# Graph attention, gated feed-forward, relational convolution and mixture-of-experts over nodes

A Trainium2 kernel in raw Bass, and a series of changes to it. Each change is traced through the code, then its result is given.

The kernel holds 3125 node rows in `xa` as 25 tiles of 125 partitions and runs five engine programs that are ordered only by semaphores. Edges are sorted into columns, Pool gathers table rows into the 16 slots of `gath`, and one-hot matmuls sum them per destination tile, first for attention and then for the relations. In the mixture-of-experts stage Pool gathers 56 tiles of 128 rows into `gath`, Tensor transposes and multiplies them, and Pool scatters the results from `y_buf` to `y_nodes`, counted by 14 semaphores `y_put`. The combine stage then loads each tile's two expert rows from `y_nodes` into five pairs of `gath` slots, counted by `y_in[t % U5]`. Vector adds them to `xa` with the weights `coef` and counts each add in `combined`, which lets Sync reuse slots and lets Activation store finished sets to `out`.

## The inputs

The reference program's inputs, by name, type and shape:

~~~text
x: float32 [3125, 256]
src: int32 [53125]
dst: int32 [53125]
edge_type_4: int32 [53125]
L0_gnn_W: float32 [256, 256]
L0_gnn_a_l: float32 [1, 4, 64]
L0_gnn_a_r: float32 [1, 4, 64]
L0_ffn_attention_mask: float32 [8, 1, 1, 256]
L0_ffn_wr: float32 [256, 1]
L0_ffn_br: float32 [1]
L0_ffn_w1: float32 [256, 1024]
L0_ffn_b1: float32 [1024]
L0_ffn_w2: float32 [1024, 256]
L0_ffn_b2: float32 [256]
L1_gnn_self_W: float32 [256, 256]
L1_gnn_self_b: float32 [256]
L1_gnn_rel_W: float32 [4, 256, 256]
L1_ffn_router_w: float32 [8, 256]
L1_ffn_w1: float32 [8, 256, 256]
L1_ffn_b1: float32 [8, 256]
L1_ffn_w2: float32 [8, 256, 256]
L1_ffn_b2: float32 [8, 256]
~~~

## The kernel

This version passes the check below. Parts that the changes do not touch are left out, as marked.

~~~python
from contextlib import ExitStack
import concourse.bass as bass
from concourse import mybir
ALU = mybir.AluOpType
ACT = mybir.ActivationFunctionType
AX = mybir.AxisListType.X
F32 = mybir.dt.float32
F16 = mybir.dt.float16
BF16 = mybir.dt.bfloat16
I32 = mybir.dt.int32
U16 = mybir.dt.uint16
ENG = mybir.EngineType
RMAX = bass.bass_isa.ReduceOp.max
N = 3125
E = 53125
D = 256
NP = 125
NT = N // NP
EC = E // NP
HEADS = 4
HD = D // HEADS
REL = 4
HID = 4 * D
HC = HID // 128
EXP = 8
TOPK = 1561
EPS = 1e-5
SLOPE = 0.2
PAIR = 256
PAIRS = (E + NT * (PAIR - 1)) // PAIR
COLS = 2 * PAIRS
GRP = 8
GROUPS = COLS // GRP
QUADS = GRP // 2
RING = 2 * GRP
TURNS = GROUPS // 2
SORT_N = 17
SORT_STEPS = EC // SORT_N
CHUNKS = ((0, 5), (5, 9), (9, 13), (13, 17))
BY_ACT, BY_DVE = 12, 14
AW = 260
U5 = 5
SETS = NT // U5
SPLIT = ((0, 375), (375, 250))
BIG = 12582912.0
LOW = 2048
MOE_TILES = (2 * N + EXP * 127) // 128
MOE_BODY = 14
MOE_HALF = MOE_BODY // 2
MOE_TURNS = MOE_TILES // MOE_BODY
W1B = 2 * D + D + 2
KTH = 32
assert GROUPS * GRP == COLS and TURNS * 2 == GROUPS and SORT_STEPS * SORT_N == EC
assert MOE_TURNS * MOE_BODY == MOE_TILES and 2 * SORT_STEPS < GROUPS
class Steps:
    def __init__(self):
        self.n = 0
    def up(self):
        self.n += 1
        return 1
class Floor:
    def __init__(self, nc, at):
        self.nc, self.at = nc, at
    def tile(self, name, shape, dt=F32):
        size = 2 if dt in (F16, BF16) else 4
        for n in shape[1:]:
            size *= n
        t = self.nc.alloc_sbuf_tensor_at(name, list(shape), dt, offset=self.at)
        self.at += (size + 31) // 32 * 32
        assert self.at <= 229344, (name, self.at)
        return t
def build(nc, x, src, dst, etype, W, a_l, a_r, wr, br, w1, b1, w2, b2,
          self_W, self_b, rel_W, router, mw1, mb1, mw2, mb2, out):
    ctx = ExitStack()
    sem = lambda name: ctx.enter_context(nc.semaphore(name))
    sems = lambda name, n: [sem(f"{name}_{k}") for k in range(n)]
    ps = ctx.enter_context(nc.psum_tensor("ps", [128, 8, 512], F32))
    h_tab = nc.dram_tensor("h_tab", [N, AW], F32, kind="Internal").ap()
    y_tab = nc.dram_tensor("y_tab", [REL * N, D], F32, kind="Internal").ap()
    w_tab = nc.dram_tensor("w_tab", [N], F32, kind="Internal").ap()
    xn_tab = nc.dram_tensor("xn_tab", [N, D], F32, kind="Internal").ap()
    y_nodes = nc.dram_tensor("y_nodes", [2 * N + MOE_TILES * 128, D], F32, kind="Internal").ap()
    base = Floor(nc, 16512)
    ident, ones, before, upto, lower, iota_n = (base.tile(n, [128, 128]) for n in ("ident", "ones", "before", "upto", "lower", "iota_n"))
    iota_c, iota_r = base.tile("iota_c", [128, COLS], F16), base.tile("iota_r", [128, 128], F16)
    zeros_e = base.tile("zeros_e", [128, EC], F16)
    xa = base.tile("xa", [NP, NT, D])
    acc = base.tile("acc", [NP, NT * AW])
    acc3 = acc[:, :].rearrange("p (t c) -> p t c", c=AW)
    gath = base.tile("gath", [128, RING, AW])
    hot = base.tile("hot", [128, RING, NP])
    stats = base.tile("stats", [NP, NT, 6])
    first_root = base.tile("first_root", [1, 1])
    mean, var, tmp25, rstd, nmr = (base.tile(n, [NP, NT]) for n in ("mean", "var", "tmp25", "rstd", "nmr"))
    xs = base.tile("xs", [NP, U5, D])
    xt = base.tile("xt", [128, U5, 2, NP])
    local = {g: base.tile(f"local_{g}", [128, COLS]) for g in "ab"}
    index = {g: base.tile(f"index_{g}", [128, COLS], I32) for g in "ab"}
    acc_at = {g: base.tile(f"acc_at_{g}", [1, PAIRS], I32) for g in "ab"}
    hl_at = {g: base.tile(f"hl_at_{g}", [1, PAIRS], I32) for g in "ab"}
    hl_parts = base.tile("hl_parts", [NP, NT * 3 * HEADS], BF16)
    gmax = base.tile("gmax", [128, HEADS])
    keys = {g: base.tile(f"key_{g}", [NP, EC], I32) for g in "ab"}
    type_i = base.tile("type_i", [NP, EC], I32)
    low = Floor(nc, base.at)
    w_cat = low.tile("w_cat", [128, 2, 264])
    w_t = low.tile("w_t", [128, 2, D])
    a_bd = low.tile("a_bd", [128, 2, 8])
    hbuf = low.tile("hbuf", [NP, U5, AW])
    hrl = low.tile("hrl", [128, NT, 2 * HEADS])
    hl_r = low.tile("hl_r", [NP, NT, HEADS])
    gm = low.tile("gm", [128, HEADS])
    plan = {g: low.tile(f"plan_{g}", [NP, 4, EC]) for g in "ab"}
    cnt, offs = (low.tile(n, [NP, NT]) for n in ("cnt", "offs"))
    tot = low.tile("tot", [NT, 4])
    starts = low.tile("starts", [NT, NT])
    reach = low.tile("reach", [NT, PAIRS])
    pair_tile = low.tile("pair_tile", [1, PAIRS])
    key_f, tile_f, pos, tmp_e, oth_f = (low.tile(n, [NP, EC]) for n in ("key_f", "tile_f", "pos", "tmp_e", "oth_f"))
    in_tile = low.tile("in_tile", [NP, NT, EC], F16)
    hi_s = low.tile("hi_s", [128, COLS])
    hot_c = low.tile("hot_c", [NP, SORT_N, COLS], F16)
    hot_r = low.tile("hot_r", [NP, SORT_N, 128], F16)
    pay = low.tile("pay", [NP, 2, SORT_N, 128], F16)
    hot_t = low.tile("hot_t", [NP, 2, GRP, 128], BF16)
    hle = low.tile("hle", [128, 2, GRP * HEADS])
    score = low.tile("score", [128, 2, 2, GRP * HEADS])
    expo = low.tile("expo", [128, 2, GRP * HEADS])
    mid = Floor(nc, base.at)
    wide = mid.tile("wide", [128, NT * D])
    self_s = mid.tile("self_s", [128, 2, D])
    sb_s = mid.tile("sb_s", [NP, D])
    moe_at = mid.at
    rel_s = mid.tile("rel_s", [128, 2, REL, D])
    ybuf_at = mid.at
    hid = mid.tile("hid", [128, HC, U5 * NP])
    w1_s = mid.tile("w1_s", [128, 2, HID])
    w2_s = mid.tile("w2_s", [128, HC, D])
    b1_s = mid.tile("b1_s", [128, HC])
    b2_s, wr_s = mid.tile("b2_s", [NP, D]), mid.tile("wr_s", [NP, D])
    br_s = mid.tile("br_s", [NP, 1])
    w_turned = mid.tile("w_turned", [NT, NP])
    w_dot, w_col, gate = (mid.tile(n, [NP, NT]) for n in ("w_dot", "w_col", "gate"))
    w_all = mid.tile("w_all", [NP, N])
    junk_d = mid.tile("junk_d", [NP, D])
    above = mid.tile("above", [NP, NT, 3])
    junk = mid.tile("junk", [NP, N], BF16)
    same = mid.tile("same", [NP, NP])
    dinv = mid.tile("dinv", [NP, NT, HEADS])
    xn_t = wide[:, 0:2 * N].rearrange("p (k n) -> p k n", k=2)
    xb = wide[0:NP, :].rearrange("p (t d) -> p t d", d=D)
    ybuf = Floor(nc, ybuf_at).tile("ybuf", [NP, U5, REL, D])
    end = Floor(nc, moe_at)
    w1b = end.tile("w1b", [128, EXP, W1B])
    mw2_s = end.tile("mw2_s", [128, EXP * 2 * D])
    r_s = end.tile("r_s", [EXP, D])
    r_t = end.tile("r_t", [128, 2, EXP])
    logit, prob, comb, sel, place, top, order = (
        end.tile(n, [NP, NT, EXP]) for n in ("logit", "prob", "comb", "sel", "place", "top", "order"))
    s1, s2 = (end.tile(n, [NP, NT]) for n in ("s1", "s2"))
    tile_id, row_id = end.tile("tile_id", [NP, 2, NT]), end.tile("row_id", [NP, 1])
    node_f, kth, empty, dump, dest_f = (end.tile(n, [128, MOE_TILES]) for n in ("node_f", "kth", "empty", "dump", "dest_f"))
    dest_i, node_i = (end.tile(n, [128, MOE_TILES], I32) for n in ("dest_i", "node_i"))
    cnt_e, offs_e = (end.tile(n, [NP, EXP]) for n in ("cnt_e", "offs_e"))
    tot_e = end.tile("tot_e", [EXP, 3])
    starts_e = end.tile("starts_e", [EXP, EXP])
    reach_e = end.tile("reach_e", [EXP, MOE_TILES])
    tile_e = end.tile("tile_e", [1, MOE_TILES])
    at_w1, at_w2 = (end.tile(n, [1, MOE_TILES], I32) for n in ("at_w1", "at_w2"))
    slot, slot_row, slot_col, coef = (end.tile(n, [NP, 2, NT]) for n in ("slot", "slot_row", "slot_col", "coef"))
    w1_now = end.tile("w1_now", [128, 2, 2, D])
    y_buf = end.tile("y_buf", [128, MOE_BODY, D])
    free = hot[:, :, :].rearrange("p s n -> p (s n)")
    x_t, hid_e = (free[:, j * 512:(j + 1) * 512].rearrange("p (b k n) -> p b k n", b=2, k=2) for j in range(2))
    hot_er = acc[:, 0:NT * 128].bitcast(F16).rearrange("p (j r) -> p j r", r=128)
    hot_ec = wide[0:NP, 0:2 * NT * MOE_TILES].bitcast(F16).rearrange("p (k t v c) -> p k t v c", k=2, v=2, c=MOE_TILES)
    w1_flat = w1b[:, :, :].rearrange("p e n -> p (e n)")
    vector_step, scalar_step, pool_step = sem("vector_step"), sem("scalar_step"), sem("pool_step")
# ... lines 179 to 186 left out
    w_turned_p, w_turned_a, wa_made, wa_copied = (sem(n) for n in ("w_turned_p", "w_turned_a", "wa_made", "wa_copied"))
    x_normed, x_turned, xt_copied = sem("x_normed"), sem("x_turned"), sem("xt_copied")
    h_made, h_copied, rows_stored = sem("h_made"), sem("h_copied"), sems("rows_stored", U5)
    rows_hot = {g: sem(f"rows_hot_{g}") for g in "ab"}
    cols_hot = {g: sem(f"cols_hot_{g}") for g in "ab"}
    weighed = {g: sem(f"payloads_weighed_{g}") for g in "ab"}
    moved = {g: sem(f"columns_moved_{g}") for g in "ab"}
    paid, sort_closed = sem("payloads_by_pool"), sem("sort_closed")
    parts_ready, gm_ready = sem("hl_parts_ready"), sem("gm_ready")
    s_gath = sems("gathered", RING)
    hot_ready, hot_turned, hot_copied = sem("hot_ready"), sem("hot_turned"), sem("hot_copied")
    picked, pick_summed, scored, exp_done = sem("picked"), sem("pick_summed"), sem("scored"), sem("exp_done")
    rows_weighed = sem("rows_weighed")
    summed = {g: sem(f"pairs_summed_{g}") for g in "ab"}
    added = {g: sem(f"pairs_added_{g}") for g in "ab"}
    acc_normed, x1_made, x_added, dotted = sem("acc_normed"), sem("x1_made"), sem("x_added"), sem("dotted")
    wcol_ready, wcol_turned, wrow_ready, w_stored, wall_in = (
        sem(n) for n in ("wcol_ready", "wcol_turned", "wrow_ready", "w_stored", "wall_in"))
    up_made, gelu_done, down_made, ffn_copied, x2_made = (sem(n) for n in ("up_made", "gelu_done", "down_made", "ffn_copied", "x2_made"))
    y_made, y_copied = sem("y_made"), sem("y_copied")
    rel_hot, self_made, self_added = sem("rel_hot"), sem("self_made"), sem("self_added")
    rs_turned, rt_copied = sem("rs_turned"), sem("rt_copied")
    third_summed, third_relu, x3_made = sem("third_summed"), sem("third_relu"), sem("x3_made")
    logit_made, logit_copied, logit_ready, prob_exp = (sem(n) for n in ("logit_made", "logit_copied", "logit_ready", "prob_exp"))
    routed, route_made = sem("routed"), sem("route_made")
    er_col, er_tile, er_row, er_hot, nodes_made = (sem(n) for n in ("er_col", "er_tile", "er_row", "er_hot", "nodes_made"))
    moe_ready = sem("moe_ready")
    turned, first_done, second_done, gelu_e, rows_in, staged, y_done = (
        sem(n) for n in ("turned", "first_done", "second_done", "gelu_e", "rows_in", "staged", "y_done"))
    y_put = sems("y_put", MOE_BODY)
    y_in, combined, out_stored = sems("y_in", U5), sem("combined"), sem("out_stored")
    ring = lambda k: (k % 2) * GRP
    matrix = lambda m: m.rearrange("(k p) n -> p k n", p=128)
    flat = lambda tile, t: tile[:, t, :]
    acc_cols = lambda t, n: acc[:, t * AW:t * AW + n]
    rows3 = lambda tile: tile.rearrange("p (s h) -> p s h", h=HEADS)
    b8 = lambda tile: tile[:, :].unsqueeze(2).to_broadcast([NP, NT, EXP])
    spread = lambda v, n: v.unsqueeze(len(v.shape)).to_broadcast([*v.shape, n])
    TURN = {"h": 0, "ffn": NT, "rel": 2 * NT, "self": 3 * NT, "moe": 4 * NT}
    def offsets(engine, table, at, n, top_value):
        return nc.values_load_multi_w_load_instructions(
            table[0:1, at:at + n], engines=[engine], min_val=0, max_val=top_value,
            skip_runtime_bounds_check_because="the tile or expert is the minimum of a count and the last one")[1]
    def setup_pool(p):
        p.memset(ones[:, :], 1.0).then_inc(pool_step, pn.up())
        p.wait_ge(pool_step, pn.n)
        for tile, op, cm in ((ident, ALU.is_equal, -1), (before, ALU.is_gt, -1), (upto, ALU.is_ge, -1), (lower, ALU.is_gt, 1)):
            p.affine_select(tile[:, :], ones[:, :], pattern=[[-cm, 128]], compare_op=op, fill=0.0, base=0, channel_multiplier=cm)
        for tile, n in ((iota_c, COLS), (iota_r, 128), (iota_n, 128)):
            p.iota(tile[:, :], [[1, n]], base=0, channel_multiplier=0, allow_small_or_imprecise_dtypes=True)
        p.memset(zeros_e[:, :], 0.0).then_inc(pool_ready, 1)
        p.memset(pos[:, :], 0.0).then_inc(pool_ready, 1)
        p.memset(a_bd[:, :, :], 0.0).then_inc(pool_ready, 1)
        p.memset(hrl[:, :, :], -3.0e38).then_inc(pool_ready, 1)
        p.memset(acc[:, :], 0.0).then_inc(pool_ready, 1)
    def setup_sync(s):
        ev = lambda v: v.rearrange("(p c) -> p c", c=EC)
        s.dma_start(keys["a"][:, :], ev(src)).then_inc(src_in, 16)
        s.dma_start(keys["b"][:, :], ev(dst)).then_inc(dst_in, 16)
        s.dma_start(type_i[:, :], ev(etype)).then_inc(typ_in, 16)
        s.dma_start(w_cat[:, :, 0:D], matrix(W)).then_inc(w_in, 16)
        s.wait_ge(pool_ready, ABD)
        for h in range(HEADS):
            for k, a in ((0, a_r), (4, a_l)):
                s.dma_start(a_bd[(h % 2) * HD:(h % 2 + 1) * HD, h // 2, k + h:k + h + 1],
                            a[0, h, :].rearrange("(d o) -> d o", o=1)).then_inc(a_in, 16)
        s.dma_start(xa[:, :, :], x.rearrange("(t p) d -> p t d", p=NP)).then_inc(x_in, 16)
    def count_tiles(v, g):
        v.tensor_copy(key_f[:, :], keys[g][:, :]).then_inc(vector_step, vn.up())
        v.wait_ge(vector_step, vn.n)
        v.tensor_scalar(tile_f[:, :], key_f[:, :], 1.0 / NP, -(NP - 1) / 2 / NP, ALU.mult, ALU.add).then_inc(vector_step, vn.up())
        v.wait_ge(vector_step, vn.n)
        v.tensor_scalar(tile_f[:, :], tile_f[:, :], BIG, BIG, ALU.add, ALU.subtract).then_inc(vector_step, vn.up())
        v.wait_ge(vector_step, vn.n)
        for q in range(NT):
            ins = v.tensor_scalar(in_tile[:, q, :], tile_f[:, :], float(q), None, ALU.is_equal, ALU.add, accum_out=cnt[:, q:q + 1])
        ins.then_inc(counted, 1)
# ... lines 264 to 281 left out
    def tile_starts_tensor(t, n):
        t.wait_ge(counted, 3 * n + 1)
        t.matmul(ps[0:NT, 4, 0:1], cnt[:, :], ones[0:NP, 0:1], start=True, stop=True).then_inc(starts_made, 1)
        t.wait_ge(counted, 3 * n + 2)
        t.matmul(ps[0:NT, 4, 8:9], upto[0:NT, 0:NT], tot[:, 1:2], start=True, stop=True).then_inc(starts_made, 1)
        t.matmul(ps[0:NP, 7, 0:NT], before[0:NP, 0:NP], cnt[:, :], start=True, stop=False)
        t.matmul(ps[0:NP, 7, 0:NT], ones[0:NT, 0:NP], starts[:, :], start=False, stop=True).then_inc(starts_made, 1)
        t.wait_ge(counted, 3 * n + 3)
        t.matmul(ps[0:1, 4, 0:PAIRS], ones[0:NT, 0:1], reach[:, :], start=True, stop=True).then_inc(starts_made, 1)
# ... lines 291 to 327 left out
    def norm_factors_scalar(a, n):
        a.activation(first_root[:, :], ones[0:1, 0:1], ACT.Sqrt)
        a.wait_ge(var_ready, n)
        a.activation(tmp25[:, :], var[:, :], ACT.Sqrt).then_inc(root_done, 1)
    def h_scalar(a):
# ... lines 333 to 338 left out
        for step in range(NT + 2):
            t = step
            if t < NT:
                if t >= U5:
                    a.wait_ge(x_turned, t - U5 + 1)
                a.activation(xs[:, t % U5, :], flat(xa, t), ACT.Identity, bias=nmr[:, t:t + 1], scale=rstd[:, t:t + 1]).then_inc(x_normed, 1)
            t = step - 1
            if 0 <= t < NT:
# ... lines 347 to 390 left out
    def h_sync(s):
        for t in range(NT):
            s.wait_ge(h_copied, t + 1)
            s.dma_start(h_tab[t * NP:(t + 1) * NP, :], hbuf[:, t % U5, :]).then_inc(rows_stored[t % U5], 16)
    def rows_hot_step(v, g, i, c):
        lo, hi = CHUNKS[c]
        per = 3 if g == "a" else 4
        n = min(hi, BY_ACT) - lo if g == "a" else hi - lo
        if n <= 0:
            return
        if i:
            v.wait_ge(weighed[g], per * (i - 1) + c + 1)
        at = i * SORT_N + lo
        v.tensor_tensor(hot_r[:, lo:lo + n, :], iota_r[0:NP, :].unsqueeze(1).to_broadcast([NP, n, 128]),
                        plan[g][:, 0, at:at + n].unsqueeze(2).to_broadcast([NP, n, 128]), ALU.is_equal).then_inc(rows_hot[g], 1)
    def col_hot_step(v, g, i, c, j):
        lo, hi = CHUNKS[c]
        if j == lo and i:
            v.wait_ge(moved[g], 4 * (i - 1) + c + 1)
        at = i * SORT_N + j
        ins = v.tensor_scalar(hot_c[:, j, :], iota_c[0:NP, :], plan[g][:, 1, at:at + 1], None, ALU.is_equal)
        if g == "a" and BY_ACT <= j < BY_DVE:
            for k in range(2):
                ins = v.tensor_scalar(pay[:, k, j, :], iota_r[0:NP, :], plan[g][:, 0, at:at + 1], plan[g][:, 2 + k, at:at + 1],
                                      ALU.is_equal, ALU.mult)
        if j == hi - 1:
            ins.then_inc(cols_hot[g], 1)
    def hot_steps(v, g, i, c):
        rows_hot_step(v, g, i, c)
        if g == "b" or c < 3:
            yield
        for j in range(*CHUNKS[c]):
            col_hot_step(v, g, i, c, j)
            yield
# ... lines 425 to 450 left out
    def open_sort(t):
        for k in range(2):
            t.matmul(ps[:, 6 + k, 0:COLS], zeros_e[0:NP, 0:128], iota_c[0:NP, :], start=True, stop=False, skip_group_check=True)
    def close_sort(t):
        for k in range(2):
            ins = t.matmul(ps[:, 6 + k, 0:COLS], zeros_e[0:NP, 0:128], iota_c[0:NP, :], start=False, stop=True, skip_group_check=True)
        ins.then_inc(sort_closed, 1)
    def unpack(v, g, n):
        v.wait_ge(sort_closed, n)
        v.tensor_scalar(hi_s[:, :], ps[:, 6, 0:COLS], 1.0 / 128, -(NP / 2) / 128, ALU.mult, ALU.add).then_inc(vector_step, vn.up())
        v.wait_ge(vector_step, vn.n)
        v.tensor_scalar(hi_s[:, :], hi_s[:, :], BIG, BIG, ALU.add, ALU.subtract).then_inc(vector_step, vn.up())
        v.wait_ge(vector_step, vn.n)
        v.scalar_tensor_tensor(index[g][:, :], hi_s[:, :], float(LOW), ps[:, 7, 0:COLS], ALU.mult, ALU.add)
        v.scalar_tensor_tensor(local[g][:, :], hi_s[:, :], -128.0, ps[:, 6, 0:COLS], ALU.mult, ALU.add).then_inc(vector_step, vn.up())
        v.wait_ge(vector_step, vn.n)
        v.tensor_scalar(local[g][:, :], local[g][:, :], -1.0, None, ALU.add).then_inc(slots_ready, 1)
    def sort_a_pool(p):
        p.wait_ge(planned, 1)
        for i in range(SORT_STEPS):
            if i:
                p.wait_ge(moved["a"], 4 * i)
            for j in range(BY_DVE, SORT_N):
                at = i * SORT_N + j
                for k in range(2):
                    ins = p.tensor_scalar(pay[:, k, j, :], iota_r[0:NP, :], plan["a"][:, 0, at:at + 1], plan["a"][:, 2 + k, at:at + 1],
                                          ALU.is_equal, ALU.mult)
                ins.then_inc(paid, 1)
# ... lines 479 to 520 left out
    def front_scalar(a):
        a.wait_ge(pool_ready, CONSTS)
        norm_factors_scalar(a, 1)
        h_scalar(a)
        a.wait_ge(planned, 1)
        for i in range(SORT_STEPS):
            for c in range(4):
                weigh_step(a, "a", i, c)
    def front_tensor(t):
        t.wait_ge(pool_ready, CONSTS)
        tile_starts_tensor(t, 0)
        h_tensor(t)
        tile_starts_tensor(t, 1)
        t.wait_ge(planned, 2)
        open_sort(t)
        for i in range(SORT_STEPS):
            for c in range(4):
                move_step(t, "a", i, c)
        close_sort(t)
    def gather_group(p, k, table, width, g, turn):
        for half in range(2):
            if turn >= 2:
                p.wait_ge(summed[g], QUADS * (turn - 2) + 2 * (half + 1))
            for s in range(half * 4, half * 4 + 4):
                col = k * GRP + s
                p.indirect_dma_start(gath[:, ring(k) + s, 0:width], None, table,
                                     bass.IndirectOffsetOnAxis(ap=index[g][:, col:col + 1], axis=0)
                                     ).then_inc(s_gath[ring(k) + s], 16)
    def attention_pool(p):
        p.wait_ge(gm_ready, 1)
        p.partition_all_reduce(gmax[:, :], gm[:, :], 128, RMAX).then_inc(pool_ready, 1)
        p.wait_ge(slots_ready, 1)
        for u in range(U5):
            p.wait_ge(rows_stored[u], 16 * SETS)
        for k in range(GROUPS):
            gather_group(p, k, h_tab, AW, "a", k)
    def one_hots(v, k, g, ready):
        if k >= 2:
            v.wait_ge(summed[g], QUADS * (k - 1))
        at = local[g][:, k * GRP:(k + 1) * GRP]
        v.tensor_tensor(hot[:, ring(k):ring(k) + GRP, :], iota_n[:, 0:NP].unsqueeze(1).to_broadcast([128, GRP, NP]),
                        at.unsqueeze(2).to_broadcast([128, GRP, NP]), ALU.is_equal).then_inc(ready, 1)
    def add_pair(v, g, q, offset, width):
        v.wait_ge(summed[g], q + 1)
        if q:
            v.wait_ge(added[g], q)
        at = acc[:, bass.ds(offset, width)]
        v.tensor_tensor(at, at, ps[0:NP, 4 + q % 2, 0:width], ALU.add).then_inc(added[g], 1)
    def sum_pair(t, g, k, j, width):
        q = QUADS * k + j
        if q >= 2:
            t.wait_ge(added[g], q - 1)
        for e in range(2):
            s = ring(k) + 2 * j + e
            ins = t.matmul(ps[0:NP, 4 + q % 2, 0:width], hot[:, s, :], gath[:, s, 0:width], start=(e == 0), stop=(e == 1))
        ins.then_inc(summed[g], 1)
    def attention_vector(v):
# ... lines 578 to 580 left out
        for k in range(GROUPS + 1):
# ... lines 582 to 585 left out
            if late >= 0:
# ... lines 587 to 592 left out
                for s in range(lo, lo + GRP):
                    v.wait_ge(s_gath[s], 16 * (late // 2 + 1))
                v.tensor_tensor(rows3(score[:, g, 0, :]), rows3(hle[:, g, :]), gath[:, lo:lo + GRP, D:AW], ALU.add).then_inc(vector_step, vn.up())
                next(first, None)
                v.wait_ge(vector_step, vn.n)
# ... lines 598 to 625 left out
    def attention_scalar(a):
        for k in range(GROUPS + 1):
            late, lo = k - 1, ring(k - 1)
            if late >= 0:
                a.wait_ge(scored, late + 1)
                a.activation(gath[:, lo:lo + GRP, D:AW], rows3(expo[:, late % 2, :]), ACT.Exp).then_inc(exp_done, 1)
            if k < GROUPS:
                for half in range(2):
# ... lines 634 to 692 left out
    def ffn_pool(p):
        for i in range(SETS):
            at = slice(i * U5, (i + 1) * U5)
            p.wait_ge(acc_normed, i + 1)
            p.tensor_tensor(xa[:, at, :], xa[:, at, :], acc3[:, at, 0:D], ALU.add).then_inc(x1_made, 1)
        for t in range(NT):
            p.wait_ge(x_normed, TURN["ffn"] + t + 1)
            p.tensor_tensor(flat(xa, t), flat(xa, t), xs[:, t % U5, :], ALU.add).then_inc(x_added, 1)
    def ffn_vector(v):
        v.wait_ge(added["a"], PAIRS)
# ... lines 703 to 720 left out
        for step in range(NT + 1):
            t = step
            if t < NT:
                if t >= U5:
                    v.wait_ge(x_turned, TURN["ffn"] + t - U5 + 1)
                    v.wait_ge(x_added, t - U5 + 1)
                    v.wait_ge(dotted, t - U5 + 1)
                v.tensor_scalar(xs[:, t % U5, :], flat(xa, t), rstd[:, t:t + 1], nmr[:, t:t + 1], ALU.mult, ALU.add).then_inc(x_normed, 1)
            t = step - 1
            if t >= 0:
# ... lines 731 to 761 left out
        for i in range(SETS):
            for t in range(i * U5, (i + 1) * U5):
                v.wait_ge(ffn_copied, t + 1)
                v.scalar_tensor_tensor(flat(xa, t), acc_cols(t, D), gate[:, t:t + 1], flat(xa, t), ALU.mult, ALU.add).then_inc(x2_made, 1)
            for t in range(i * U5, (i + 1) * U5):
                v.wait_ge(x2_made, t + 1)
# ... lines 768 to 788 left out
    def turn_tile(t_eng, t, stage):
        t_eng.wait_ge(x_normed, TURN[stage] + t + 1)
        if t >= 2:
            t_eng.wait_ge(xt_copied, TURN[stage] + t - 1)
        for k in range(2):
            ins = t_eng.transpose(ps[:, t % 2, k * NP:(k + 1) * NP], xs[:, t % U5, k * 128:(k + 1) * 128], ident[0:NP, 0:NP])
        ins.then_inc(x_turned, 1)
# ... lines 796 to 824 left out
    def norm_tile(v, t, stage):
        if t >= U5:
            v.wait_ge(x_turned, TURN[stage] + t - U5 + 1)
        v.tensor_scalar(xs[:, t % U5, :], flat(xa, t), rstd[:, t:t + 1], nmr[:, t:t + 1], ALU.mult, ALU.add).then_inc(x_normed, 1)
    def table_vector(v):
        for t in range(NT):
            norm_tile(v, t, "rel")
    def table_pool(p):
        p.wait_ge(x2_made, NT)
        p.memset(acc[:, :], 0.0).then_inc(pool_ready, 1)
        p.memset(gath[:, :, D:AW], 1.0).then_inc(pool_ready, 1)
    def table_tensor(t_eng):
        t_eng.wait_ge(rel_in, 16 * 6)
# ... lines 838 to 852 left out
    def table_scalar(a):
        for step in range(NT + 1):
# ... lines 855 to 861 left out
            if t >= 0:
                b = 2 + 2 * (t % 2)
                a.wait_ge(y_made, t + 1)
                if t >= U5:
                    a.wait_ge(rows_stored[t % U5], 16 * (SETS + t // U5))
                a.copy(ybuf[:, t % U5, :, :].rearrange("p (a r) d -> p a (r d)", a=2), ps[0:NP, b:b + 2, :]).then_inc(y_copied, 1)
    def table_sync(s):
        y_rows = y_tab.rearrange("(r n) d -> n r d", r=REL)
        for t in range(NT):
            s.wait_ge(y_copied, t + 1)
            s.dma_start(y_rows[t * NP:(t + 1) * NP, :, :], ybuf[:, t % U5, :, :]).then_inc(rows_stored[t % U5], 16)
    def relation_sync(s):
        bcast = lambda row, k: row.rearrange("(o d) -> o d", o=1).to_broadcast([k, row.shape[0]])
        for u in range(U5):
            s.wait_ge(rows_stored[u], 16 * 2 * SETS)
        s.dma_start(r_s[:, :], router).then_inc(moe_in, 16)
        for e in range(EXP):
# ... lines 879 to 884 left out
    MOE_IN = 16 * (1 + 3 * EXP + 2)
    def relation_pool(p):
        for u in range(U5):
            p.wait_ge(rows_stored[u], 16 * 2 * SETS)
        p.wait_ge(slots_ready, 2)
        for k in range(GROUPS):
            gather_group(p, k, y_tab, D, "b", k)
    def relation_vector(v):
# ... lines 893 to 895 left out
        for i in range(TURNS):
# ... lines 897 to 899 left out
            if i < NT:
                v.wait_ge(x_turned, TURN["self"] + i)
                v.tensor_scalar(xs[:, 0, :], flat(xa, i), rstd[:, i:i + 1], nmr[:, i:i + 1], ALU.mult, ALU.add).then_inc(x_normed, 1)
            for j in range(QUADS):
                add_pair(v, "b", 2 * QUADS * i + j, at[j], D + 1)
            if i < NT:
                v.wait_ge(self_made, i + 1)
                v.tensor_tensor(flat(xb, i), ps[0:NP, 1, 0:D], sb_s[:, :], ALU.add).then_inc(self_added, 1)
            for j in range(QUADS, 2 * QUADS):
                add_pair(v, "b", 2 * QUADS * i + j, at[j], D + 1)
    def relation_scalar(a):
        for i in range(NT):
            a.wait_ge(x_turned, TURN["self"] + i + 1)
            if i:
                a.wait_ge(self_made, i)
            a.copy(xt[:, 0, :, :], ps[:, 0, 0:2 * NP].rearrange("p (k n) -> p k n", k=2)).then_inc(xt_copied, 1)
# ... lines 916 to 938 left out
    def route_pool(p):
# ... lines 940 to 943 left out
        for t in range(NT):
            p.wait_ge(third_relu, t + 1)
            p.tensor_tensor(flat(xa, t), flat(xa, t), flat(xb, t), ALU.add).then_inc(x3_made, 1)
        for t in range(NT):
            p.wait_ge(x_normed, TURN["moe"] + t + 1)
            p.tensor_tensor(flat(xa, t), flat(xa, t), xs[:, t % U5, :], ALU.add).then_inc(x_added, 1)
        for k in range(2):
            p.wait_ge(er_col, k + 1)
            p.tensor_tensor(hot_ec[:, k, :, 1, :], hot_ec[:, k, :, 0, :], spread(tile_id[:, k, :], MOE_TILES), ALU.mult).then_inc(er_tile, 1)
    def route_scalar(a):
        a.wait_ge(rs_turned, 1)
        a.copy(r_t[:, :, :], ps[:, 0, 0:2 * EXP].rearrange("p (k e) -> p k e", k=2)).then_inc(rt_copied, 1)
        for t in range(NT):
            a.wait_ge(third_summed, t + 1)
            a.activation(flat(xb, t), flat(xb, t), ACT.Relu).then_inc(third_relu, 1)
        norm_factors_scalar(a, 4)
        for step in range(NT + 1):
# ... lines 961 to 975 left out
    def route_tensor(t_eng):
# ... lines 977 to 999 left out
        t_eng.wait_ge(routed, 3)
        t_eng.matmul(ps[0:1, 4, 0:MOE_TILES], ones[0:EXP, 0:1], reach_e[:, :], start=True, stop=True).then_inc(route_made, 1)
        for k in range(2):
            t_eng.wait_ge(er_hot, k + 1)
            t_eng.wait_ge(er_row, k + 1)
            for t in range(NT):
                ins = t_eng.matmul(ps[:, 6, 0:2 * MOE_TILES], hot_er[:, k * NT + t, :], hot_ec[:, k, t, :, :].rearrange("p v c -> p (v c)"),
                                   start=(k == 0 and t == 0), stop=(k == 1 and t == NT - 1))
        ins.then_inc(nodes_made, 1)
    def route_sync(s):
        s.wait_ge(norm_ready, 4)
        for u in range(U5):
            s.dma_start(y_nodes[u:u + 1, 0:16], xs[0:1, u, 0:16]).then_inc(rows_stored[u], 16)
        for t in range(NT):
            s.wait_ge(x_normed, TURN["moe"] + t + 1)
            s.dma_start(xn_tab[t * NP:(t + 1) * NP, :], xs[:, t % U5, :]).then_inc(rows_stored[t % U5], 16)
    def route_vector(v):
# ... lines 1017 to 1022 left out
        for step in range(NT + U5):
            t = step
            if t < NT:
                v.scalar_tensor_tensor(flat(xb, t), acc_cols(t, D), s2[:, t:t + 1], flat(xb, t), ALU.mult, ALU.add).then_inc(third_summed, 1)
            t = step - U5
            if t >= 0:
# ... lines 1029 to 1034 left out
        for t in range(NT):
            if t >= U5:
                v.wait_ge(x_added, NT + t - U5 + 1)
            v.wait_ge(rows_stored[t % U5], 16 * (2 * SETS + 1 + t // U5))
            norm_tile(v, t, "moe")
        v.wait_ge(logit_copied, NT)
# ... lines 1041 to 1086 left out
        v.wait_ge(vector_step, vn.n)
        v.tensor_scalar(reach_e[:, :], iota_c[0:EXP, 0:MOE_TILES], tot_e[:, 2:3], None, ALU.is_ge).then_inc(routed, 1)
        v.wait_ge(route_made, 3)
        v.tensor_scalar(offs_e[:, :], ps[0:NP, 7, 0:EXP], -1.0, None, ALU.add).then_inc(vector_step, vn.up())
# ... lines 1091 to 1094 left out
        v.wait_ge(route_made, 4)
        v.tensor_scalar(tile_e[:, :], ps[0:1, 4, 0:MOE_TILES], float(EXP - 1), None, ALU.min).then_inc(vector_step, vn.up())
        v.wait_ge(vector_step, vn.n)
        v.tensor_scalar(at_w1[:, :], tile_e[:, :], float(W1B), None, ALU.mult)
# ... lines 1099 to 1112 left out
        for k in range(2):
            v.tensor_tensor(hot_ec[:, k, :, 0, :], iota_r[0:NP, 0:MOE_TILES].unsqueeze(1).to_broadcast([NP, NT, MOE_TILES]),
                            spread(slot_col[:, k, :], MOE_TILES), ALU.is_equal).then_inc(er_col, 1)
        for k in range(2):
            v.tensor_tensor(hot_er[:, k * NT:(k + 1) * NT, :], iota_r[0:NP, :].unsqueeze(1).to_broadcast([NP, NT, 128]),
# ... lines 1118 to 1121 left out
        v.wait_ge(vector_step, vn.n)
        v.tensor_reduce(coef[:, 1, :], sel[:, :, :], AX, ALU.add)
        v.tensor_tensor(comb[:, :, :], comb[:, :, :], sel[:, :, :], ALU.subtract).then_inc(vector_step, vn.up())
        v.wait_ge(vector_step, vn.n)
        v.tensor_reduce(coef[:, 0, :], comb[:, :, :], AX, ALU.add)
        v.wait_ge(nodes_made, 1)
        tiles, rows = ps[:, 6, MOE_TILES:2 * MOE_TILES], ps[:, 6, 0:MOE_TILES]
        v.tensor_scalar(kth[:, :], tiles, float(KTH), None, ALU.is_ge).then_inc(vector_step, vn.up())
        v.wait_ge(vector_step, vn.n)
        v.scalar_tensor_tensor(node_f[:, :], kth[:, :], -float(KTH), tiles, ALU.mult, ALU.add).then_inc(vector_step, vn.up())
        v.wait_ge(vector_step, vn.n)
        v.scalar_tensor_tensor(node_f[:, :], node_f[:, :], float(NP), rows, ALU.mult, ALU.add).then_inc(vector_step, vn.up())
# ... lines 1134 to 1142 left out
    def moe_pool(p):
        p.wait_ge(moe_ready, 1)
        for u in range(U5):
            p.wait_ge(rows_stored[u], 16 * (3 * SETS + 1))
        def gather_x(u):
            if u >= MOE_BODY:
                p.wait_ge(turned, u - MOE_BODY + 1)
            p.indirect_dma_start(gath[:, u % MOE_BODY, 0:D], None, xn_tab,
                                 bass.IndirectOffsetOnAxis(ap=node_i[:, u:u + 1], axis=0)).then_inc(s_gath[u % MOE_BODY], 16)
        for u in range(MOE_BODY):
            gather_x(u)
        for u in range(MOE_TILES):
            p.wait_ge(y_done, u + 1)
            p.indirect_dma_start(y_nodes, bass.IndirectOffsetOnAxis(ap=dest_i[:, u:u + 1], axis=0),
                                 y_buf[:, u % MOE_BODY, :], None).then_inc(y_put[u % MOE_BODY], 16)
            if u + MOE_BODY < MOE_TILES:
                gather_x(u + MOE_BODY)
    def moe_gathered(u):
        uses = 2 * TURNS + u // MOE_BODY + 1
        return 16 * uses
    def moe_tensor(t):
        t.wait_ge(moe_ready, 1)
        for step in range(MOE_TILES + 2):
            u = step
            if u < MOE_TILES:
                t.wait_ge(s_gath[u % MOE_BODY], moe_gathered(u))
                if u >= 2:
                    t.wait_ge(rows_in, u - 1)
                for k in range(2):
                    ins = t.transpose(ps[:, u % 2, k * 128:(k + 1) * 128], gath[:, u % MOE_BODY, k * 128:(k + 1) * 128], ident[:, :])
                ins.then_inc(turned, 1)
            u = step - 1
            if 0 <= u < MOE_TILES:
                t.wait_ge(rows_in, u + 1)
                t.wait_ge(staged, u + 1)
# ... lines 1178 to 1195 left out
    def moe_vector(v):
        v.wait_ge(moe_in, MOE_IN)
        at = {}
        for step in range(MOE_TILES + 2):
            u = step
            if u < MOE_TILES:
                if u % MOE_BODY == 0:
                    at[u // MOE_BODY] = offsets(ENG.DVE, at_w1, u, MOE_BODY, (EXP - 1) * W1B)
                if u >= 2:
                    v.wait_ge(first_done, u - 1)
                w1_at = at[u // MOE_BODY][u % MOE_BODY]
                v.tensor_copy(w1_now[:, u % 2, :, :].rearrange("p k n -> p (k n)"), w1_flat[:, bass.ds(w1_at, 2 * D)]).then_inc(staged, 1)
                v.wait_ge(turned, u + 1)
                v.tensor_copy(x_t[:, u % 2, :, :].rearrange("p k n -> p (k n)"), ps[:, u % 2, 0:256]).then_inc(rows_in, 1)
            u = step - 2
            if u >= 0:
                v.wait_ge(second_done, u + 1)
                if u >= MOE_BODY:
                    v.wait_ge(y_put[u % MOE_BODY], 16 * (u // MOE_BODY))
                w1_at = at[u // MOE_BODY][u % MOE_BODY]
                v.tensor_tensor(y_buf[:, u % MOE_BODY, :], ps[:, 4 + u % 2, 0:D], w1_flat[:, bass.ds(w1_at + 2 * D, D)], ALU.add).then_inc(y_done, 1)
    def moe_scalar(a):
        a.wait_ge(moe_ready, 1)
        a.wait_ge(moe_in, MOE_IN)
        for u in range(MOE_TILES):
            if u % MOE_BODY == 0:
                b_at = offsets(ENG.Activation, at_w1, u, MOE_BODY, (EXP - 1) * W1B)
            a.wait_ge(first_done, u + 1)
            if u >= 2:
                a.wait_ge(second_done, u - 1)
            for c in range(2):
                ins = a.activation(hid_e[:, u % 2, c, :], ps[:, 2 + u % 2, c * 128:(c + 1) * 128], ACT.Gelu,
                                   bias=w1_flat[:, bass.ds(b_at[u % MOE_BODY] + 3 * D + c, 1)])
            ins.then_inc(gelu_e, 1)
    def combine_sync(s):
        y_rows = y_nodes[0:2 * N, :].rearrange("(t p k) d -> p t k d", p=NP, k=2)
        s.wait_ge(turned, MOE_TILES)
        for u in range(MOE_BODY):
            s.wait_ge(y_put[u], 16 * MOE_TURNS)
        for t in range(NT):
            if t >= U5:
                s.wait_ge(combined, 2 * (t - U5 + 1))
            u = t % U5
            s.dma_start(gath[0:NP, 2 * u:2 * u + 2, 0:D], y_rows[:, t, :, :]).then_inc(y_in[u], 16)
        s.wait_ge(out_stored, 16 * SETS)
    def combine_vector(v):
        v.wait_ge(x_added, 2 * NT)
        for t in range(NT):
            u = t % U5
            v.wait_ge(y_in[u], 16 * (t // U5 + 1))
            for k in range(2):
                if k:
                    v.wait_ge(combined, 2 * t + 1)
                v.scalar_tensor_tensor(flat(xa, t), gath[0:NP, 2 * u + k, 0:D], coef[:, k, t:t + 1], flat(xa, t), ALU.mult, ALU.add
                                       ).then_inc(combined, 1)
    def combine_scalar(a):
        out_rows = out.rearrange("(t p) d -> p t d", p=NP)
        for i in range(SETS):
            at = slice(i * U5, (i + 1) * U5)
            a.wait_ge(combined, 2 * U5 * (i + 1))
            a.dma_start(out_rows[:, at, :], xa[:, at, :]).then_inc(out_stored, 16)
    with ctx, nc.Block() as block:
        @block.sync
        def _(s):
            setup_sync(s)
            h_sync(s)
            ffn_sync(s)
            table_sync(s)
            relation_sync(s)
            route_sync(s)
            combine_sync(s)
        @block.gpsimd
        def _(p):
            setup_pool(p)
            sort_a_pool(p)
            attention_pool(p)
            ffn_pool(p)
            table_pool(p)
            relation_pool(p)
            route_pool(p)
            moe_pool(p)
        @block.vector
        def _(v):
            front_vector(v)
            attention_vector(v)
            ffn_vector(v)
            table_vector(v)
            relation_vector(v)
            route_vector(v)
            moe_vector(v)
            combine_vector(v)
        @block.scalar
        def _(a):
            front_scalar(a)
            attention_scalar(a)
            ffn_scalar(a)
            table_scalar(a)
            relation_scalar(a)
            route_scalar(a)
            moe_scalar(a)
            combine_scalar(a)
        @block.tensor
        def _(t):
            front_tensor(t)
            attention_tensor(t)
            ffn_tensor(t)
            table_tensor(t)
            relation_tensor(t)
            route_tensor(t)
            moe_tensor(t)
_INS = ["x", "src", "dst", "edge_type_4", "L0_gnn_W", "L0_gnn_a_l", "L0_gnn_a_r", "L0_ffn_wr", "L0_ffn_br",
        "L0_ffn_w1", "L0_ffn_b1", "L0_ffn_w2", "L0_ffn_b2", "L1_gnn_self_W", "L1_gnn_self_b", "L1_gnn_rel_W",
        "L1_ffn_router_w", "L1_ffn_w1", "L1_ffn_b1", "L1_ffn_w2", "L1_ffn_b2"]
def kernel(**inputs):
# ... lines 1310 to 1315 left out
    for name in _INS:
        a = _np.ascontiguousarray(inputs[name])
        arrays[f"in_{name}"] = a
        args.append(nc.dram_tensor(f"in_{name}", a.shape, _mybir.dt.from_np(a.dtype), kind="ExternalInput").ap())
    args.append(nc.dram_tensor("out_0", (N, D), F32, kind="ExternalOutput").ap())
    build(nc, *args)
    r = _run(nc, [arrays], core_ids=[0])
    return r.results[0]["out_0"]
~~~

## The check

Each version is built for the chip and then run in the instruction-level simulator with its race detector on. The run must end, and the outputs must be finite and agree with the reference within bounds. A version can fail by a data race (a PSUM bank conflict among them), a semaphore race, a deadlock, NaN or inf, wrong values, a read of memory that it has not written, or a refusal by the build. The simulator fills memory that was never written with NaN and refuses most reads of bytes that still belong to an earlier tile.

## Change 1, to the kernel above

~~~diff
--- before.py
+++ after.py
@@ -1227,33 +1227,41 @@
                 ins = a.activation(hid_e[:, u % 2, c, :], ps[:, 2 + u % 2, c * 128:(c + 1) * 128], ACT.Gelu,
                                    bias=w1_flat[:, bass.ds(b_at[u % MOE_BODY] + 3 * D + c, 1)])
             ins.then_inc(gelu_e, 1)
+    SPANS = (slice(0, 112), slice(112, NP))
+    SET = U5 * 2 * D
+    set_rows = [m.rearrange("p (t k d) -> p t k d", t=U5, k=2) for m in (
+        acc[:, 0:SET], acc[:, SET:2 * SET], wide[0:NP, 0:SET], wide[0:NP, SET:2 * SET],
+        gath[:, :, :].rearrange("p s c -> p (s c)")[0:NP, 0:SET])]
+    def combine_loads(eng, sets):
+        y_rows = y_nodes[0:2 * N, :].rearrange("(t p k) d -> p t k d", p=NP, k=2)
+        eng.wait_ge(turned, MOE_TILES)
+        for u in range(MOE_BODY):
+            eng.wait_ge(y_put[u], 16 * MOE_TURNS)
+        for i in sets:
+            for at in SPANS:
+                eng.dma_start(set_rows[i][at], y_rows[at, i * U5:(i + 1) * U5, :, :]).then_inc(y_in[i], 16)
     def combine_sync(s):
-        y_rows = y_nodes[0:2 * N, :].rearrange("(t p k) d -> p t k d", p=NP, k=2)
-        s.wait_ge(turned, MOE_TILES)
-        for u in range(MOE_BODY):
-            s.wait_ge(y_put[u], 16 * MOE_TURNS)
-        for t in range(NT):
-            if t >= U5:
-                s.wait_ge(combined, 2 * (t - U5 + 1))
-            u = t % U5
-            s.dma_start(gath[0:NP, 2 * u:2 * u + 2, 0:D], y_rows[:, t, :, :]).then_inc(y_in[u], 16)
-        s.wait_ge(out_stored, 16 * SETS)
+        out_rows = out.rearrange("(t p) d -> p t d", p=NP)
+        s.wait_ge(nodes_made, 1)
+        combine_loads(s, (0, 2, 4))
+        for i in range(SETS):
+            tiles = slice(i * U5, (i + 1) * U5)
+            s.wait_ge(combined, 2 * U5 * (i + 1))
+            for at in SPANS:
+                s.dma_start(out_rows[at, tiles, :], xa[at, tiles, :]).then_inc(out_stored, 16)
+        s.wait_ge(out_stored, 16 * 2 * SETS)
     def combine_vector(v):
         v.wait_ge(x_added, 2 * NT)
         for t in range(NT):
-            u = t % U5
-            v.wait_ge(y_in[u], 16 * (t // U5 + 1))
+            i, u = t // U5, t % U5
+            v.wait_ge(y_in[i], 32)
             for k in range(2):
                 if k:
                     v.wait_ge(combined, 2 * t + 1)
-                v.scalar_tensor_tensor(flat(xa, t), gath[0:NP, 2 * u + k, 0:D], coef[:, k, t:t + 1], flat(xa, t), ALU.mult, ALU.add
+                v.scalar_tensor_tensor(flat(xa, t), set_rows[i][:, u, k, :], coef[:, k, t:t + 1], flat(xa, t), ALU.mult, ALU.add
                                        ).then_inc(combined, 1)
     def combine_scalar(a):
-        out_rows = out.rearrange("(t p) d -> p t d", p=NP)
-        for i in range(SETS):
-            at = slice(i * U5, (i + 1) * U5)
-            a.wait_ge(combined, 2 * U5 * (i + 1))
-            a.dma_start(out_rows[:, at, :], xa[:, at, :]).then_inc(out_stored, 16)
+        combine_loads(a, (1, 3))
     with ctx, nc.Block() as block:
         @block.sync
         def _(s):
~~~

The combine loads now fetch five tiles of `y_nodes` rows at a time into parts of `acc`, `wide` and `gath`, issued by two engines in two partition spans, and the output stores move to `combine_sync`. Two things are to be checked: whether every earlier access to `acc`, `wide` and `gath` has finished before the loads overwrite them, and whether `y_in[i]` at 32 means both spans of set `i` have landed.

`hot_er` lies in `acc[:, 0:3200]` and `hot_ec` in `wide[0:NP, 0:2800]`; the matmuls that end in `nodes_made` read both. `route_vector` executes `v.wait_ge(nodes_made, 1)` before Vector reaches `moe_vector`. Pool's reads of `xb` precede its `x_added` increments from 26 on, for which `route_vector` waits up to 45. Each loading queue waits for 64 on all 14 `y_put`, four scatters apiece, and a scatter follows a `y_done` that Vector raises behind those waits. Activation, which does not name `nodes_made`, is therefore covered too. Set 4 takes the first 2560 of the 2600 columns of `gath` slots 0 to 9, and `turned` at 56 counts every transpose of the gathered tiles, each behind its `s_gath` wait.

Entry `y_in[i]` gets 16 from the span 0 to 112 and 16 from the span 112 to 125 of set `i`, and no other transfer increments it. Its final total is 32, so 32 needs all of both transfers, in whichever order they finish. Tile `t` reads `set_rows[i][:, u, k, :]` of that set. Each set has its own region, so no load waits on `combined`, and the stores add 160 to `out_stored`, as awaited.

Verdict: it passes the check.

Result: the version passed the check.

## Change 2, to the kernel above

~~~diff
--- before.py
+++ after.py
@@ -1241,8 +1241,8 @@
     def combine_vector(v):
         v.wait_ge(x_added, 2 * NT)
         for t in range(NT):
-            u = t % U5
-            v.wait_ge(y_in[u], 16 * (t // U5 + 1))
+            i, u = t // U5, t % U5
+            v.wait_ge(y_in[i], 32)
             for k in range(2):
                 if k:
                     v.wait_ge(combined, 2 * t + 1)
~~~

In `combine_vector` the wait before each tile is now on `y_in[i]` at 32, with `i` the tile's set, while `combine_sync` keeps its loads. Two things are to be checked: whether each `y_in[i]` can reach 32 given the `combined` counts that `combine_sync` waits for, and whether that wait guarantees that tile `t`'s rows are in the `gath` slots `combine_vector` reads.

`combine_sync` issues tiles 0 to 4 without waiting on `combined`, one load each, which brings `y_in[0]` to `y_in[4]` to 16. From tile 5 it first executes `s.wait_ge(combined, 2 * (t - U5 + 1))`, which is 2 for tile 5, the next load that adds to `y_in[0]`. `combined` is raised only by `combine_vector`, after its wait on `y_in`. For tile 0 that wait is `v.wait_ge(y_in[i], 32)` with `i` equal to 0. Vector needs tile 5's load to lift 16 to 32, and that load needs two increments that Vector gives only after that wait. `combine_scalar` waits for `combined` at 10 and supplies nothing. The circle is closed.

Tile `t` lands in slots `2 * u` and `2 * u + 1` and is counted on `y_in[t % U5]`, while the wait names `y_in[t // U5]`. Tile 1 would read slots 2 and 3 on the count of `y_in[0]`. This second fault is not reached, because Vector is already parked at tile 0 and the kernel never ends.

Verdict: it deadlocks.

Result: the version deadlocked.

~~~text
DeadlockException: Deadlock detected!
simulate(): machine quiescent with 17 timeline(s) still parked — deadlock:
  core 0 I-13741: parked on SemWait { wait: SyncWait { sync_type: semaphore, id: 231, ant_name: Some("y_in_0"), wait_mode: sem_ge_imm, wait_value: Some(32), wait_reg: None }, receive_overhead_ns: 7 }
  core 0 I-13743: parked on DeviceAcquire { device: Engine { engine: DVE, component: WAIT_STAGE }, role: OTHER, parts: DeviceParts { mask: 65535, mode: 0 } }
  core 0 I-13745: parked on DeviceAcquire { device: Engine { engine: DVE, component: WAIT_STAGE }, role: OTHER, parts: DeviceParts { mask: 65535, mode: 0 } }
  core 0 I-13747: parked on DeviceAcquire { device: Engine { engine: DVE, component: WAIT_STAGE }, role: OTHER, parts: DeviceParts { mask: 65535, mode: 0 } }
[cut]
~~~

## Change 3, on top of change 1

~~~diff
--- before.py
+++ after.py
@@ -1228,22 +1228,23 @@
                                    bias=w1_flat[:, bass.ds(b_at[u % MOE_BODY] + 3 * D + c, 1)])
             ins.then_inc(gelu_e, 1)
     SPANS = (slice(0, 112), slice(112, NP))
-    SET = U5 * 2 * D
-    set_rows = [m.rearrange("p (t k d) -> p t k d", t=U5, k=2) for m in (
-        acc[:, 0:SET], acc[:, SET:2 * SET], wide[0:NP, 0:SET], wide[0:NP, SET:2 * SET],
-        gath[:, :, :].rearrange("p s c -> p (s c)")[0:NP, 0:SET])]
-    def combine_loads(eng, sets):
+    def pair_rows(t):
+        if t < 12:
+            return acc[:, t * 2 * D:(t + 1) * 2 * D].rearrange("p (k d) -> p k d", k=2)
+        if t < 24:
+            return wide[0:NP, (t - 12) * 2 * D:(t - 11) * 2 * D].rearrange("p (k d) -> p k d", k=2)
+        return gath[0:NP, MOE_BODY:MOE_BODY + 2, 0:D]
+    def combine_loads(eng, first):
         y_rows = y_nodes[0:2 * N, :].rearrange("(t p k) d -> p t k d", p=NP, k=2)
-        eng.wait_ge(turned, MOE_TILES)
         for u in range(MOE_BODY):
             eng.wait_ge(y_put[u], 16 * MOE_TURNS)
-        for i in sets:
+        for t in range(first, NT, 2):
             for at in SPANS:
-                eng.dma_start(set_rows[i][at], y_rows[at, i * U5:(i + 1) * U5, :, :]).then_inc(y_in[i], 16)
+                eng.dma_start(pair_rows(t)[at], y_rows[at, t, :, :]).then_inc(y_in[t % U5], 16)
     def combine_sync(s):
         out_rows = out.rearrange("(t p) d -> p t d", p=NP)
         s.wait_ge(nodes_made, 1)
-        combine_loads(s, (0, 2, 4))
+        combine_loads(s, 0)
         for i in range(SETS):
             tiles = slice(i * U5, (i + 1) * U5)
             s.wait_ge(combined, 2 * U5 * (i + 1))
@@ -1253,15 +1254,14 @@
     def combine_vector(v):
         v.wait_ge(x_added, 2 * NT)
         for t in range(NT):
-            i, u = t // U5, t % U5
-            v.wait_ge(y_in[i], 32)
+            v.wait_ge(y_in[t % U5], 32 * (t // U5 + 1))
             for k in range(2):
                 if k:
                     v.wait_ge(combined, 2 * t + 1)
-                v.scalar_tensor_tensor(flat(xa, t), set_rows[i][:, u, k, :], coef[:, k, t:t + 1], flat(xa, t), ALU.mult, ALU.add
+                v.scalar_tensor_tensor(flat(xa, t), pair_rows(t)[:, k, :], coef[:, k, t:t + 1], flat(xa, t), ALU.mult, ALU.add
                                        ).then_inc(combined, 1)
     def combine_scalar(a):
-        combine_loads(a, (1, 3))
+        combine_loads(a, 1)
     with ctx, nc.Block() as block:
         @block.sync
         def _(s):
~~~

The loads become one pair of transfers per tile into the places `pair_rows` gives, alternate tiles go to the two queues, `y_in[t % U5]` counts them, and the wait on `turned` goes. Two things are to be checked: whether earlier readers of the `acc`, `wide` and `gath` regions are done without that wait, and whether `y_in[t % U5]` at `32 * (t // U5 + 1)` implies that tile `t` has landed.

`pair_rows` places tiles 0 to 11 in 6144 columns of `acc`, tiles 12 to 23 in 6144 columns of `wide`, and tile 24 in `gath` slots 14 and 15. The expert gathers and transposes use slot `u % MOE_BODY`, at most 13, so `turned` concerned no reader of those two slots. Their relation-stage readers are matmuls of `sum_pair`, for which `add_pair` waits until `summed["b"]` is 232. The matmuls that read `acc` and `wide` end in `nodes_made`, which Vector awaits before any `y_done`, hence before any scatter counted in `y_put`. The first place holds.

`y_in[0]` counts tiles 0, 5, 10, 15 and 20, two transfers of 16 each. Tiles 0, 10 and 20 go out on Sync, 5 and 15 on Activation, and no wait separates one load from the next. For tile 0 Vector waits for 32. One span of tile 0 and one span of tile 5 also make 32, with tile 0's other span still in flight. The Trainium skill's DMA page describes this hazard for transfers in flight that share a semaphore. The wait on `y_in[0]` is ambiguous, and on a chip Vector can read stale rows.

Verdict: it fails with a semaphore race.

Result: the version failed with a semaphore race.

~~~text
SemaphoreRace: DVE (I-13737) waits for semaphore $231 y_in_0 >= 32, which can be met by SP (I-408) (incremented it to 16), SP (I-409) (incremented it to 32) and also by SP (I-409) (incremented it to 32), Activation (I-17892) (incremented it to 48): on hardware the wait may pass after either.
~~~
